# A change to a kernel

A Trainium2 kernel in raw Bass for eight cores. Each change is traced through the code before it is run; then its result is given, and at the end why.

## The inputs

From the reference program:

~~~python
kernel_name = 'mk_macaron_d1_jaxref_4096_70c49c'
~~~

The reference program's inputs, by name, type and shape, before any split over the cores:

~~~text
L0_attn_x: float32 [2, 4096, 4096]
L0_attn_Wq: float32 [4096, 4096]
L0_attn_Wk: float32 [128, 4096]
L0_attn_Wv: float32 [128, 4096]
L0_attn_Wo: float32 [4096, 4096]
L0_ffn_W_base: float32 [4096, 4096]
L0_ffn_b_base: float32 [4096]
L0_ffn_W_router: float32 [8, 4096]
L0_ffn_A: float32 [8, 16, 4096]
L0_ffn_B: float32 [8, 4096, 16]
~~~

## The kernel

This version passes the check below. Parts that the changes do not touch are left out, as marked.

~~~python
import numpy as np
import concourse.bass as bass
import concourse.mybir as mybir
from concourse.bass_utils import run_bass_kernel_spmd
from contextlib import ExitStack
F32 = mybir.dt.float32
BF16 = mybir.dt.bfloat16
AX = mybir.AxisListType
ALU = mybir.AluOpType
ACT = mybir.ActivationFunctionType
D = 4096
NC = 32
H = 32
DH = 128
OWN = 1024
EXT = 1536
NKC = EXT // 128
SCALE = 1.0 / float(np.sqrt(128.0))
EPS = 1e-5
AW = 56784
PE, ACE, DVE, POOL, SP = "tensor", "scalar", "vector", "gpsimd", "sync"
ENGS = (SP, POOL, ACE, DVE, PE)
class Prog:
    def __init__(self):
        self.ops = {e: [] for e in ENGS}
        self.cnt = {e: 0 for e in ENGS}
    def emit(self, e, fn, waits=(), inc=True):
        self.ops[e].append((fn, tuple(t for t in waits if t is not None), e if inc else None, 1))
        if inc:
            self.cnt[e] += 1
        return (e, self.cnt[e])
    def dma(self, e, sem, out, in_, waits=()):
        self.cnt.setdefault(sem, 0)
        self.cnt[sem] += 16
        self.ops[e].append((lambda q, o=out, i=in_: q.dma_start(out=o, in_=i),
                            tuple(t for t in waits if t is not None), sem, 16))
        return (sem, self.cnt[sem])
    def drain(self, e=DVE):
        self.ops[e].append((lambda v: v.drain(), (), None, 0))
    def now(self, e):
        return (e, self.cnt[e]) if self.cnt[e] else None
def resh(ap, shape):
    names = [chr(97 + i) for i in range(len(shape))]
    return ap.rearrange("p (" + " ".join(names) + ") -> p " + " ".join(names),
                        **{n: s for n, s in zip(names, shape)})
class Region:
    def __init__(self, t, off, words):
        self.t, self.off, self.end = t, off, off + words
    def f32(self, words, shape=None):
        o = self.off
        self.off += words
        assert self.off <= self.end, (self.off, self.end)
        ap = self.t[:, o:o + words]
        return resh(ap, shape) if shape else ap
    def bf16(self, n, shape=None):
        ap = self.f32((n + 1) // 2).bitcast(BF16)
        return resh(ap, shape) if shape else ap
    def sub(self, words):
        o = self.off
        self.off += words
        assert self.off <= self.end, (self.off, self.end)
        return Region(self.t, o, words)
    def again(self):
        return Region(self.t, self.off, self.end - self.off)
def build():
    nc = bass.Bass("TRN2", target_bir_lowering=False, dynamic_dma_scratch_size=2048)
    dt = lambda n, s, d=F32, k="ExternalInput": nc.dram_tensor(n, s, d, kind=k).ap()
    xp_h = dt("xp", [12, 128, NC * 128])
    xr_h = dt("xr", [3, NC, 128, 512])
    wb_h = dt("wb", [NC, 128, D])
# ... lines 71 to 75 left out
    wr_h = dt("wr", [128, NC * 8])
    bs_h = dt("bs", [128, D])
    bb_h = dt("bb", [128, NC])
    cos_h = dt("cosx", [3, 128, 512])
    sin_h = dt("sinx", [3, 128, 512])
    a01_h = dt("a01", [128, 16])
    vm_h = dt("vm", [128, NKC])
    eye_h = dt("eye", [128, 128])
    out_h = dt("out", [2, NC, 128, 512], F32, "ExternalOutput")
    x1h = dt("x1h", [3, NC, 128, 512], F32, "Internal")
    x2h = dt("x2h", [2, NC, 128, 512], F32, "Internal")
    ctx = ExitStack()
    E = ctx.enter_context
    arena = E(nc.sbuf_tensor("arena", [128, AW], F32))
    PS = E(nc.psum_tensor("PS", [128, 4096], F32))
    bank = lambda b: PS[:, b * 512:(b + 1) * 512]
    bankh = lambda b: PS[:, b * 512:(b + 1) * 512].bitcast(BF16)
    pr = Prog()
    root = Region(arena, 0, AW)
    cst = root.sub(1488)
    XCR = [root.sub(8192) for _ in range(3)]
    OR = root.sub(16384)
    WR = [root.sub(2048) for _ in range(3)]
    SGR = root.sub(4096)
    KVR = root.sub(4096)
    xc = [r.again().bf16(NC * 512, (NC, 512)) for r in XCR]
    wring = [r.bf16(NC * 128, (NC, 128)) for r in WR]
    stg_r = SGR.again()
    stg = [stg_r.f32(2048) for _ in range(2)]
    idb = cst.bf16(128)
    onesb = cst.bf16(128)
    onesf = cst.f32(128)
    one1 = cst.f32(1)
    eps1 = cst.f32(1)
    eps4 = cst.f32(1)
    bh = cst.f32(NC)
    vmf = cst.f32(NKC)
    vmb = cst.bf16(NKC)
    a01 = cst.f32(16)
    eyef = cst.f32(128)
    rst = cst.f32(NC * 8)
    ltm = cst.f32(32, (4, 8))
    eq1 = cst.f32(32, (4, 8))
    eq2 = cst.f32(32, (4, 8))
    msk = cst.f32(32, (4, 8))
    m1 = cst.f32(4)
    m2 = cst.f32(4)
    dm = cst.f32(4)
    p1 = cst.f32(4)
    p2 = cst.f32(4)
    rcol = cst.f32(4)
    hwt = cst.bf16(512)
    msb = [cst.f32(128) for _ in range(2)]
    o1 = OR.again()
    ring_r = o1.sub(4736)
    ring = [ring_r.again().f32(4608)[:, k * 512:(k + 1) * 512] for k in range(9)]
    f_ar = ring_r.bf16(NC * 136, (NC, 136))
    f_sq = ring_r.bf16(NC * 128, (NC, 128))
    f_hs = ring_r.f32(512)
    f1 = dict(ar=f_ar,
              acc1=o1.f32(1536), acc2=o1.f32(1536))
    bbr = o1.sub(2048)
    f1["bb"] = bbr.again().bf16(D)
    csr = [bbr.f32(512) for _ in range(4)]
    hwr = o1.sub(768)
    f1["hw"] = hwr.bf16(EXT)
    rhr = o1.sub(1536)
    f1["rh"] = rhr.again().f32(1536)
    tabh = [rhr.f32(512) for _ in range(2)]
    xsr = o1.sub(2048)
    f1["xs"] = [xsr.f32(512) for _ in range(4)]
    tmr = o1.sub(1024)
    f1["tmp"] = [tmr.f32(512) for _ in range(2)]
    sqr = o1.sub(1024)
    f1["sqs"] = [sqr.again().f32(1024)[:, k * 512:(k + 1) * 512] for k in range(2)]
    vTb = [sqr.bf16(512) for _ in range(2)]
    OT = OR.again().bf16(2 * H * 512, (2, H, 512))
    ring2 = [OR.again().f32(8192)[:, k * 512:(k + 1) * 512] for k in range(16)]
    x1r = XCR[1].again()
    f2 = dict(ar=x1r.bf16(NC * 136, (NC, 136)), bb=x1r.bf16(D),
              xs=[x1r.f32(512) for _ in range(4)], tmp=[x1r.f32(512) for _ in range(2)],
              hw=x1r.bf16(OWN))
    kv2 = KVR.again()
    f2.update(acc1=kv2.f32(1024), acc2=kv2.f32(1024), sqs=[kv2.f32(512) for _ in range(2)],
              rh=kv2.f32(1024))
    kvr = KVR.again()
    krb = kvr.bf16(EXT)
    vext = kvr.bf16(NKC * 130, (NKC, 130))
    tab = [[kvr.f32(512) for _ in range(2)] for _ in range(2)]
    att = XCR[2].again()
    sgb = [att.bf16(3072) for _ in range(2)]
    rt1 = [att.f32(512) for _ in range(2)]
    rt2 = [att.f32(512) for _ in range(2)]
    qrb = [att.bf16(512) for _ in range(2)]
    utm = [att.f32(128) for _ in range(4)]
    obf = [att.bf16(128) for _ in range(8)]
    usm = [att.f32(8) for _ in range(2)]
    x2v = XCR[2].again().f32(8192)
    xbuf = [KVR.again().f32(4096), x2v[:, 0:4096], x2v[:, 4096:8192], SGR.again().f32(4096)]
    pr.dma(SP, "cst", eyef, eye_h)
    pr.dma(SP, "cst", bh, bb_h)
    pr.dma(SP, "cst", vmf, vm_h)
    pr.dma(SP, "cst", a01, a01_h)
    c_cst = pr.dma(SP, "cst", rst, wr_h)
    pr.emit(DVE, lambda v: v.memset(onesb, 1.0 / D))
    pr.emit(DVE, lambda v: v.memset(onesf, 1.0 / D))
    pr.emit(DVE, lambda v: v.memset(one1, 1.0))
    pr.emit(DVE, lambda v: v.memset(eps1, EPS))
    c_set = pr.emit(DVE, lambda v: v.memset(eps4, 4.0 * EPS))
    pr.emit(DVE, lambda v: v.tensor_copy(idb, eyef), [c_cst])
    pr.emit(DVE, lambda v: v.tensor_copy(vmb, vmf))
    pr.drain()
    c_con = pr.emit(DVE, lambda v: v.tensor_scalar(bh, bh, 0.5, None, ALU.mult))
    stg_free = [None, None]
    stg_n = [0]
    def stage(src, dst, extra=None, parts=1):
        k = stg_n[0] % 2
        stg_n[0] += 1
        g = pr.dma(SP, "stg%d" % k, stg[k], src, [stg_free[k]])
        s3 = resh(stg[k], (16, 128))
        c = None
        for j in range(parts):
            n = 16 // parts
            c = pr.emit(ACE, lambda a, d=dst[:, j * n:(j + 1) * n, :], s=s3[:, j * n:(j + 1) * n, :]:
                        a.activation(d, s, ACT.Copy), [g, extra] if j == 0 else [])
        stg_free[k] = c
        return c
    wt_n = [0]
    wt_done = {}
    def wtile(src, parts=1, half=None, k=None):
        if half in (None, 0):
            k = wt_n[0]
            wt_n[0] += 1
            wt_done[k] = {"tok": [None, None]}
        w = wring[k % 3]
        free = wt_done[k - 3].get("end") if k >= 3 else None
        if k >= 3:
            assert free is not None, k
        for hf in ((0, 1) if half is None else (half,)):
            wt_done[k]["tok"][hf] = stage(src[:, hf * 2048:(hf + 1) * 2048],
                                          w[:, hf * 16:(hf + 1) * 16, :],
                                          free if hf == 0 else None, parts)
        return k
    g_n = [0]
    bank_free = {}
    def kpart(wk, rhs_t, rdy=(), stop=False, chunks=range(NC), g=None, per=None):
        w = wring[wk % 3]
        tk = wt_done[wk]["tok"]
        if g is None:
            g = g_n[0]
            g_n[0] += 1
        b = g % 4
        tok = None
        for n, c in enumerate(chunks):
            ws = []
            if n == 0:
                ws = [tk[0], bank_free.get(b)] + list(rdy)
            if c == 16:
                ws = ws + [tk[1]]
            fin = (n == len(chunks) - 1)
            tok = pr.emit(PE, lambda t, c=c, b=b, w=w, n=n, fin=fin, r=rhs_t: t.matmul(
                bank(b), w[:, c, :], r[:, c, :], start=(n == 0), stop=(fin and stop)), ws, fin)
            if per is not None:
                per(n)
        return g, tok
    ar_free = [None, None]
    def aphase_piece(f, xct, p, rdy, lo=None):
        b = 4 + p // 2
        o = (p % 2) * 256
        tok = None
        for c in range(NC):
            ws = list(rdy) + [ar_free[p // 2]] if c == 0 else []
            tok = pr.emit(PE, lambda t, c=c, b=b, o=o, p=p: t.matmul(
                bank(b)[:, o:o + 136], xct[:, c, p * 128:(p + 1) * 128], f["ar"][:, c, :],
                start=(c == 0), stop=(c == NC - 1)), ws, c == NC - 1)
        return tok
    gt = {"d": None, "a": None, "pe": None}
    def gating(f, t, a_tok, r_tok, b6_free):
        arv = resh(PS[:, 4 * 512:6 * 512], (4, 256))
        rh = f["rh"][:, t * 512:(t + 1) * 512]
        tok = None
        for p in range(4):
            tok = pr.emit(PE, lambda q, p=p: q.matmul(
                bank(6)[:, p:p + 1], rh[0:1, p * 128:(p + 1) * 128], one1[0:1, 0:1],
                start=True, stop=True), [r_tok, b6_free, c_set] if p == 0 else [], p == 3)
        rc = pr.emit(ACE, lambda a: a.activation(rcol, bank(6)[:, 0:4], ACT.Copy), [tok, gt["d"]])
        pr.emit(DVE, lambda v: v.tensor_copy(ltm, arv[:, :, 128:136]), [a_tok])
        pr.drain()
        pr.emit(DVE, lambda v: v.reduce_max(m1, ltm, axis=AX.X))
        pr.drain()
        b8 = lambda x: x.unsqueeze(2).broadcast_to([128, 4, 8])
        pr.emit(DVE, lambda v: v.tensor_tensor(eq1, ltm, b8(m1), ALU.is_equal))
        pr.drain()
        pr.emit(DVE, lambda v: v.scalar_tensor_tensor(msk, eq1, -1e30, ltm, ALU.mult, ALU.add))
        pr.drain()
        pr.emit(DVE, lambda v: v.reduce_max(m2, msk, axis=AX.X))
        pr.drain()
        pr.emit(DVE, lambda v: v.tensor_tensor(eq2, msk, b8(m2), ALU.is_equal))
        pr.emit(DVE, lambda v: v.tensor_tensor(dm, m1, m2, ALU.subtract))
        pr.drain()
        d = pr.emit(DVE, lambda v: v.tensor_tensor(dm, dm, rcol, ALU.mult), [rc])
        pr.emit(ACE, lambda a: a.activation(p1, dm, ACT.Sigmoid, scale=2.0), [d])
        s = pr.emit(ACE, lambda a: a.activation(p2, dm, ACT.Sigmoid, scale=-2.0))
        pr.emit(DVE, lambda v: v.scalar_tensor_tensor(eq1, eq1, 2.0, b8(p1), ALU.mult, ALU.mult), [s])
        pr.emit(DVE, lambda v: v.scalar_tensor_tensor(eq2, eq2, 2.0, b8(p2), ALU.mult, ALU.mult))
        pr.drain()
        pr.emit(DVE, lambda v: v.tensor_tensor(eq1, eq1, eq2, ALU.add))
        pr.drain()
        h4 = resh(hwt, (4, 8, 16))
        tok = None
        for p in range(4):
            tok = pr.emit(DVE, lambda v, p=p: v.tensor_tensor(
                h4[:, p], resh(arv[:, p, 0:128], (8, 16)),
                eq1[:, p, :].unsqueeze(2).broadcast_to([128, 8, 16]), ALU.mult), [gt["pe"]] if p == 0 else [])
        gt["d"] = tok
        tp = None
        for p in range(4):
            tp = pr.emit(PE, lambda q, p=p: q.transpose(
                bankh(4)[:, p * 128:(p + 1) * 128], hwt[:, p * 128:(p + 1) * 128], idb),
                [tok] if p == 0 else [], p == 3)
        gt["pe"] = tp
        hw = pr.emit(ACE, lambda a: a.activation(
            f["hw"][:, t * 512:(t + 1) * 512], bankh(4)[:, 0:512], ACT.Copy), [tp])
        ar_free[0], ar_free[1] = hw, tok
        return hw
    def bpart(f, of, t, g, hw_tok):
        return pr.emit(PE, lambda q, b=g % 4: q.matmul(
            bank(b), f["bb"][:, of * 128:(of + 1) * 128], f["hw"][:, t * 512:(t + 1) * 512],
            start=False, stop=True), [hw_tok])
    ev_n = [0]
    xs_ld = {}
    xs_free = [[] for _ in range(4)]
    st_tok = {}
    def load_xs(f, n, src, extra=()):
        k = n % 4
        xs_ld[n] = pr.dma(SP, "xs%d" % k, f["xs"][k], src, list(xs_free[k]) + list(extra))
    acc_tok = {}
    tmp_free = [None, None]
    sqs_free = [None, None]
    def evac(f, kind, of, t, g, mm, dst, stat=True):
        n = ev_n[0]
        ev_n[0] += 1
# ... lines 318 to 320 left out
        b = g % 4
        if kind == "ffn":
            tm = f["tmp"][j]
            e = pr.emit(DVE, lambda v: v.tensor_tensor(
                tm, bank(b), f["rh"][:, t * 512:(t + 1) * 512], ALU.mult), [mm, xs_ld[n]])
            pr.drain()
            ev = pr.emit(DVE, lambda v: v.scalar_tensor_tensor(
                xs, tm, bh[:, of:of + 1], xs, ALU.add, ALU.add))
        else:
            e = ev = pr.emit(DVE, lambda v: v.tensor_tensor(xs, bank(b), xs, ALU.add), [mm, xs_ld[n]])
        bank_free[b] = e
        st = pr.dma(POOL, "st%d" % k, dst, xs, [ev])
        st_tok[(kind, of, t)] = st
        free = [st]
        if stat:
            a1 = f["acc1"][:, t * 512:(t + 1) * 512]
            a2 = f["acc2"][:, t * 512:(t + 1) * 512]
            s = f["sqs"][j]
            sq = pr.emit(ACE, lambda a: a.activation(s, xs, ACT.Square), [ev, sqs_free[j]])
            p = pr.emit(POOL, lambda q: q.tensor_tensor(a1, a1, xs, ALU.add), [ev, acc_tok.get((f is f2, t))])
            q2 = pr.emit(POOL, lambda q: q.tensor_tensor(a2, a2, s, ALU.add), [sq])
            acc_tok[(f is f2, t)] = q2
            sqs_free[j] = q2
            acc_tok[t] = q2
            free += [p, sq]
        xs_free[k] = free
        return ev
    xp_ld = {}
    xb_free = [None] * 4
    A0 = {}
    def xslot(i):
        return i % 3 if i < 8 else (0, 3)[i % 2]
    def load_piece(i):
        k = xslot(i)
        ex = [xb_free[k]]
        if k == 3:
            ex += [stg_free[0], stg_free[1]]
        xp_ld[i] = pr.dma(SP, "xp%d" % k, xbuf[k], xp_h[i], ex)
    hs_free = [None]
    msb_free = [None, None]
    b6_free = [None]
    b7_free = [None]
    sq_free = [None]
    mean_tok = {}
    ctr_tok = {}
    var_tok = {}
    ap_tok = {}
    def piece_mean(i):
        x = xbuf[xslot(i)]
        pr.emit(POOL, lambda q: q.tensor_tensor(f_hs, x[:, 0:512], x[:, 512:1024], ALU.add),
                [xp_ld[i], hs_free[0]])
        tok = pr.now(POOL)
        for k in range(2, 8):
            tok = pr.emit(POOL, lambda q, k=k: q.tensor_tensor(
                f_hs, f_hs, x[:, k * 512:(k + 1) * 512], ALU.add), [tok])
        mm = None
        for k in range(4):
            mm = pr.emit(PE, lambda t, k=k: t.matmul(
                bank(6)[:, 0:128], onesf, f_hs[:, k * 128:(k + 1) * 128], start=(k == 0), stop=(k == 3)),
                [tok, b6_free[0], c_set] if k == 0 else [], k == 3)
        hs_free[0] = mm
        j = i % 2
        mean_tok[i] = b6_free[0] = pr.emit(ACE, lambda a: a.activation(
            msb[j], bank(6)[:, 0:128], ACT.Copy), [mm, msb_free[j]])
    def piece_center(i):
        t, p = i // 4, i % 4
        k = xslot(i)
        x = resh(xbuf[k], (NC, 128))
        o = xc[t][:, :, p * 128:(p + 1) * 128]
        ws = [mean_tok[i], xp_ld[i]]
        if i == 8:
            ws += [xb_free[1], xb_free[2]]
        ctr_tok[i] = xb_free[k] = msb_free[i % 2] = pr.emit(DVE, lambda v, j=i % 2: v.tensor_tensor(
            o, x, msb[j].unsqueeze(1).broadcast_to([128, NC, 128]), ALU.subtract), ws)
        if k == 3:
            stg_free[0] = stg_free[1] = ctr_tok[i]
    def piece_var(i):
        t, p = i // 4, i % 4
        o = xc[t][:, :, p * 128:(p + 1) * 128]
        sq = pr.emit(ACE, lambda a: a.activation(f_sq, o, ACT.Square), [ctr_tok[i], sq_free[0]])
        mm = None
        for c in range(NC):
            mm = pr.emit(PE, lambda q, c=c, p=p: q.matmul(
                bank(7)[:, p * 128:(p + 1) * 128], onesb, f_sq[:, c, :],
                start=(c == 0), stop=(c == NC - 1)),
                [sq, b7_free[0]] if c == 0 else [], c == NC - 1)
        sq_free[0] = mm
        var_tok[i] = mm
    def rchain(f, t, src, tok):
        rh = f["rh"][:, t * 512:(t + 1) * 512]
        s = pr.emit(ACE, lambda a: a.activation(rh, src, ACT.Sqrt, bias=eps4, scale=4.0), [tok, c_set])
        r = pr.emit(DVE, lambda v: v.reciprocal(rh, rh), [s])
        return s, r
    load_piece(0)
    pr.emit(ACE, lambda a: a.activation(f1["ar"][:, :, 128:136], resh(rst, (NC, 8)), ACT.Copy), [c_cst])
    stage(wa_h[:, 0:2048], f1["ar"][:, 0:16, 0:128])
    ar_tok = stage(wa_h[:, 2048:4096], f1["ar"][:, 16:32, 0:128])
    load_piece(1)
    load_piece(2)
    W = {}
    W[0] = wtile(wb_h[0])
    memz = pr.emit(DVE, lambda v: v.memset(f1["acc1"], 0.0))
    memz = pr.emit(DVE, lambda v: v.memset(f1["acc2"], 0.0))
    pr.ops[POOL].append((lambda q: q.drain(), (memz,), None, 0))
    def piece_work(i):
        piece_center(i)
        ap_tok[i] = aphase_piece(f1, xc[i // 4], i % 4, [ctr_tok[i], ar_tok])
        piece_var(i)
    LD_AFTER = {4: 7, 5: 9, 6: 8, 8: 10, 9: 11}
    bb_tok = [None]
    piece_mean(0)
    for i in range(4):
        if i + 1 < 8:
            piece_mean(i + 1) if i + 1 in xp_ld else None
        piece_work(i)
        if i == 0:
            load_piece(3)
            W[1] = wtile(wb_h[1])
        if i == 1:
            load_piece(4)
            W[2] = wtile(wb_h[2])
        if i == 2:
            load_piece(5)
            stage(bs_h[:, 0:2048], resh(f1["bb"], (NC, 128))[:, 0:16, :])
            bb_tok[0] = stage(bs_h[:, 2048:4096], resh(f1["bb"], (NC, 128))[:, 16:32, :])
        if i == 3:
            load_piece(6)
    hw_tok = {}
    def tile_gate(t):
        s, r = rchain(f1, t, bank(7), var_tok[4 * t + 3])
        b7_free[0] = s
        hw_tok[t] = gating(f1, t, ap_tok[4 * t + 3], r, b6_free[0])
        b6_free[0] = pr.now(ACE)
    order = [(of, t) for t in range(3) for of in range(3)]
    order += [(of, t) for of in range(3, 29) for t in range(3)]
    order += [(of, t) for t in (2, 0, 1) for of in range(29, 32)]
    pos = {ot: n for n, ot in enumerate(order)}
    def f1_load(n):
        if n < len(order):
            of, t = order[n]
            load_xs(f1, n, xr_h[t, of])
    for n in range(4):
        f1_load(n)
    pend = []
    def f1_k(of, t, rdy=()):
        g, tok = kpart(W[of], xc[t], rdy)
        pend.append((of, t, g))
        return tok
    def f1_b():
        of, t, g = pend.pop(0)
        mm = bpart(f1, of, t, g, hw_tok[t] if of < 3 else None)
        evac(f1, "ffn", of, t, g, mm, x1h[t, of])
        f1_load(pos[(of, t)] + 4)
        return mm
    for t in range(3):
        nxt = list(range(4 * t + 4, 4 * t + 8)) if t < 2 else []
        rdy = [ctr_tok[4 * t + 3], bb_tok[0]]
        for of in range(3):
            if of == 0:
                tile_gate(t)
            wt_done[W[of]]["end"] = f1_k(of, t, rdy)
            if nxt and of < 3:
                i = nxt.pop(0)
                if i not in mean_tok:
                    piece_mean(i)
                if i + 1 < 12 and i + 1 in xp_ld and i + 1 not in mean_tok:
                    piece_mean(i + 1)
                piece_work(i)
                if i in LD_AFTER:
                    load_piece(LD_AFTER[i])
        while pend:
            f1_b()
        while nxt:
            i = nxt.pop(0)
            if i not in mean_tok:
                piece_mean(i)
            if i + 1 < 12 and i + 1 in xp_ld and i + 1 not in mean_tok:
                piece_mean(i + 1)
            piece_work(i)
            if i in LD_AFTER:
                load_piece(LD_AFTER[i])
    W[3] = wtile(wb_h[3])
    for of in range(3, 29):
        if of + 1 < 32:
            W[of + 1] = wtile(wb_h[of + 1])
        for t in range(3):
            tok = f1_k(of, t)
            f1_b()
        wt_done[W[of]]["end"] = tok
    W[30] = wtile(wb_h[30])
    W[31] = wtile(wb_h[31])
    rg_ld = {}
    rg_free = {}
    def ring_load(rg, n, src, extra):
        k = n % len(rg)
        rg_ld[n] = pr.dma(SP, "rg%d" % k, rg[k], src, [rg_free.get(k)] + list(extra))
    def bstats(f, t, extra=()):
        a1 = f["acc1"][:, t * 512:(t + 1) * 512]
        a2 = f["acc2"][:, t * 512:(t + 1) * 512]
        k1 = pr.emit(PE, lambda q: q.matmul(bank(6), onesf, a1, start=True, stop=True),
                     [acc_tok[t], b6_free[0]])
        k2 = pr.emit(PE, lambda q: q.matmul(bank(7), onesf, a2, start=True, stop=True), [b7_free[0]])
        m = b6_free[0] = pr.emit(ACE, lambda a: a.activation(a1, bank(6), ACT.Copy), [k1])
        q = pr.emit(ACE, lambda a: a.activation(a2, a1, ACT.Square), [k2, m])
        v = b7_free[0] = pr.emit(DVE, lambda v: v.tensor_tensor(a2, bank(7), a2, ALU.subtract), [q])
        return m, v
    def bcenter(f, t, c, n, rg, dst, mean_tok_, pe_tok):
        k = n % len(rg)
        o = dst[:, c, :]
        rg_free[k] = pr.emit(DVE, lambda v: v.tensor_tensor(
            o, rg[k], f["acc1"][:, t * 512:(t + 1) * 512], ALU.subtract),
            [rg_ld[n], mean_tok_, pe_tok])
        return rg_free[k]
    x1_tiles = (2, 0, 1)
    x1_seq = [(t, c) for t in x1_tiles for c in range(NC)]
    x1_n = [0]
    ar_last = hw_tok[2]
    def x1_load(k):
        for _ in range(k):
            n = x1_n[0]
            if n >= len(x1_seq):
                return
            t, c = x1_seq[n]
            ring_load(ring, n, x1h[t, c], [st_tok[("ffn", c, t)], ar_last, ctr_tok[11], sq_free[0]])
            x1_n[0] += 1
    bm = {}
    bv = {}
    ctr2 = {}
    xdone = {}
    def x1_center(a, b):
        for n in range(a, b):
            t, c = x1_seq[n]
            ctr2[(t, c)] = bcenter(f1, t, c, n, ring, xc[t], bm[t], xdone[t])
            x1_load(1)
    for t in (2,):
        for of in range(29, 32):
            tok = f1_k(of, t)
            f1_b()
        xdone[t] = tok
    x1_load(9)
    for of in range(29, 32):
        tok = f1_k(of, 0)
        f1_b()
        if of == 29:
            bm[2], bv[2] = bstats(f1, 2)
        lo = (of - 29) * 11
        x1_center(lo, min(32, lo + 11))
    xdone[0] = tok
    Wk = Wv = None
    for of in range(29, 32):
        tok = f1_k(of, 1)
        f1_b()
        wt_done[W[of]]["end"] = tok
        if of == 29:
            bm[0], bv[0] = bstats(f1, 0)
            Wk = wtile(wk_h)
        if of == 30:
            Wv = wtile(wv_h)
        if of == 31:
            WQ = {0: wtile(wq_h[0])}
# ... lines 581 to 587 left out
    r2_tok = {}
    evac_end = pr.now(DVE)
    def tables(t, j):
        a2 = f1["acc2"][:, t * 512:(t + 1) * 512]
        cs = csr[2 * j:2 * j + 2]
        pr.dma(SP, "cs%d" % j, cs[0], cos_h[t], [f1_end, cs_free[j]])
# ... lines 594 to 602 left out
    st_all = [st_tok[("ffn", 31, t)] for t in range(3)] + [st_tok[("ffn", 30, 1)], st_tok[("ffn", 29, 1)]]
    def rope(src, tb, dst, t1, t2, eng, ws, wadd=()):
        pr.emit(DVE, lambda v: v.tensor_tensor(t1, src, tb[0], ALU.mult), ws)
        pr.emit(DVE, lambda v: v.tensor_tensor(t2[0:64], src[64:128], tb[1][0:64], ALU.mult))
        e = pr.emit(DVE, lambda v: v.tensor_tensor(t2[64:128], src[0:64], tb[1][64:128], ALU.mult))
        if eng == DVE:
            pr.drain()
        return e, pr.emit(eng, lambda v: v.tensor_tensor(dst, t1, t2, ALU.add), [e] + list(wadd))
# ... lines 611 to 617 left out
        tok = None
# ... lines 619 to 628 left out
    def k_evac(t, tb):
        b = kv_bank[t][0]
        e, k = rope(bank(b), tb, krb[:, t * 512:(t + 1) * 512], f1["tmp"][0], f1["tmp"][1], DVE,
                    [kv_pe[(t, 0)], xb_free[0]])
        kv_free[b] = e
        kv_ev[(t, 0)] = k
    vtp = {}
    b7v = [None]
    def v_evac(t):
        b = kv_bank[t][1]
        j = t % 2
        kv_free[b] = pr.emit(DVE, lambda v: v.tensor_tensor(
            vTb[j], bank(b), f1["acc2"][:, t * 512:(t + 1) * 512], ALU.mult),
            [kv_pe[(t, 1)], acc_tok[1], vtp.get(j)])
# ... lines 643 to 673 left out
    NU = 2 * H
# ... lines 675 to 685 left out
    kv_done = []
    def q_mm(u, per=None):
        h, hf = u // 2, u % 2
        w = wring[WQ[h] % 3]
        tk = wt_done[WQ[h]]["tok"]
        b = u % 2
        tok = None
# ... lines 693 to 705 left out
    def q_rope(u):
        j = u % 2
        e, k = rope(bank(j), tab[u % 2], qrb[j], rt1[j], rt2[j], POOL,
                    [q_pe[u], q_rb.get(u - 2), tab_tok[u % 2]] + kv_done, [sc_ev.get((u - 2, 5))])
        q_ev[u] = e
        q_rb[u] = k
    def ext_slot(e):
        return 8 + e if e < 2 else (e - 2 if e < 10 else e)
    SB = [(2,), (3,), (4,), (5,), (0, 1), (6, 7)]
    def s_col(j, p):
        if 2 <= j <= 5:
            return (j - 2) * 512 + p * 128
        if j < 2:
            return 2048 + j * 256 + p * 128
        return 2560 + (j - 6) * 256 + (p - 2) * 128
    def score(u, k):
        hf = u % 2
# ... lines 723 to 725 left out
        tok = None
# ... lines 727 to 739 left out
        hf = u % 2
        b = 5 + p % 2
        base = 2 * (p // 2)
        tok = None
# ... lines 744 to 756 left out
    def combine(u, p):
        hf = u % 2
        b = 5 + p % 2
        U = bank(b)
# ... lines 761 to 764 left out
        Q = hf * 4 + p
# ... lines 766 to 780 left out
    def trans(u):
        h, hf = u // 2, u % 2
        tp = None
        for p in range(4):
            tp = pr.emit(PE, lambda q, p=p: q.transpose(
                bankh(7)[:, p * 128:(p + 1) * 128], obf[(u % 2) * 4 + p], idb),
                [cmb[(u, 3)], o_ev.get(u - 1), b7v[0]] if p == 0 else [], p == 3)
        tp_pe[u] = tp
        o_ev[u] = pr.emit(ACE, lambda a: a.activation(OT[:, hf, h, :], bankh(7)[:, 0:512], ACT.Copy),
                          [tp] + o_ws)
    o_ws = []
    def slot(u, filler):
        if u < NU:
            q_rope(u)
        def per(c):
            if u >= 1 and u - 1 < NU:
                if c == 0:
# ... lines 798 to 813 left out
    SC_AT = [13, 15, 18, 23, 26, 29]
# ... lines 815 to 829 left out
    WT = {}
    wo_g = {}
    def wo_k(of, t, rdy=(), per=None, chunks=range(NC), g=None):
        return kpart(WT[of], OT[:, t], rdy, stop=True, chunks=chunks, g=g, per=per)
    for u in range(NU):
        h, hf = u // 2, u % 2
# ... lines 836 to 846 left out
    g_n[0] = 0
    def fill_a(per):
        rd = [o_ev[NU - 4], q_ev[NU - 2]]
        wo_g[(0, 0)] = kpart(WT[0], OT[:, 0], rd, stop=False, chunks=range(0, 31), g=0, per=per)
    slot(u, fill_a)
    def fill_b(per):
        rd = [o_ev[NU - 3], q_ev[NU - 1]]
        wo_g[(0, 1)] = kpart(WT[0], OT[:, 1], rd, stop=False, chunks=range(0, 31), g=1, per=per)
    slot(NU, fill_b)
    att_pe = av_end[NU - 1]
    def last_h(t, g, tok):
        return pr.emit(PE, lambda q: q.matmul(bank(g), wring[WT[0] % 3][:, 31, :], OT[:, t, 31, :],
                                              start=False, stop=True), [tok])
# ... lines 860 to 876 left out
    def wo_load(n):
        if n < len(worder):
            of, t = worder[n]
            load_xs(f2, n, x1h[t, of])
# ... lines 881 to 888 left out
    def wo_group(of, t):
        g, mm = wo_k(of, t, [sb_free[2], sb_free[3]] if g_n[0] < 4 else [])
        evac(f2, "wo", of, t, g, mm, x2h[t, of])
        wo_load(wpos[(of, t)] + 4)
        return mm
    wstart = True
    for of in range(1, 29):
        if of + 2 < 32:
            pass
        tok = None
# ... lines 899 to 925 left out
    for of in range(29, 32):
        tok = wo_group(of, 0)
    o0_done = tok
    b6_free[0] = kv_free[5]
    b7_free[0] = o_ev[NU - 1]
    b6_free[0] = cmb[(NU - 1, 3)]
# ... lines 932 to 938 left out
    def x2_load(k):
        for _ in range(k):
            n = x2_n[0]
            if n >= len(x2_seq):
                return
            t, c = x2_seq[n]
            ring_load(ring2, n, x2h[t, c], [st_tok[("wo", c, t)], o0_done])
            x2_n[0] += 1
    def x2_center(a, b):
        for n in range(a, b):
            t, c = x2_seq[n]
            ctr3[(t, c)] = bcenter(f2, t, c, n, ring2, xc3[t], bm2[t], tp_pe[NU - 1])
            x2_load(1)
# ... lines 952 to 954 left out
    WF = {}
    for of in range(29, 32):
        tok = wo_group(of, 1)
# ... lines 958 to 963 left out
    ar_free[0] = kv_free[4]
    ar_free[1] = cmb[(NU - 1, 2)]
    rchain_tok = {}
    hw2 = {}
    def rchain2(t):
        a2 = f2["acc2"][:, t * 512:(t + 1) * 512]
        s, r = rchain(f2, t, a2, bv2[t])
        rchain_tok[t] = r
# ... lines 972 to 975 left out
    def f2_load(n):
        if n < len(forder):
            of, t = forder[n]
            load_xs(f2, base_n + n, x2h[t, of], [st_tok[("wo", of, t)]])
    for n in range(4):
        f2_load(n)
    pend2 = []
    def f2_k(of, t, chase=False):
        g, tok = None, None
        if chase:
            w = wring[WF[of] % 3]
            tk = wt_done[WF[of]]["tok"]
            g = g_n[0]
            g_n[0] += 1
            b = g % 4
            for c in range(NC):
                ws = [ctr3[(t, c)]]
                if c == 0:
                    ws += [tk[0], bank_free.get(b)]
                if c == 16:
                    ws += [tk[1]]
                tok = pr.emit(PE, lambda q, c=c, b=b: q.matmul(
                    bank(b), w[:, c, :], xc3[t][:, c, :], start=(c == 0), stop=False), ws, c == NC - 1)
        else:
            g, tok = kpart(WF[of], xc3[t])
        pend2.append((of, t, g))
        return tok
    def f2_b():
        of, t, g = pend2.pop(0)
        mm = bpart(f2, of, t, g, hw2[t] if of < 3 else None)
        evac(f2, "ffn", of, t, g, mm, out_h[t, of], stat=False)
        f2_load(fpos[(of, t)] + 4)
        return mm
    f2_k(0, 0, True)
    bm2[1], bv2[1] = bstats(f2, 1)
    rchain2(0)
    x2_center(32, 42)
    f2_k(1, 0)
    for p in range(4):
        at = aphase_piece(f2, xc3[0], p, [ar2_tok])
    hw2[0] = None
    x2_center(42, 50)
    f2_k(2, 0)
    hw2[0] = gating(f2, 0, at, rchain_tok[0], b6_free[0])
    b6_free[0] = pr.now(ACE)
    rchain2(1)
    x2_center(50, 64)
    wt_done[WF[0]]["end"] = f2_k(0, 1, True)
    WF[3] = wtile(wb_h[3])
    for _ in range(3):
        f2_b()
    wt_done[WF[1]]["end"] = f2_k(1, 1)
    WF[4] = wtile(wb_h[4])
    for p in range(4):
        at = aphase_piece(f2, xc3[1], p, [])
    wt_done[WF[2]]["end"] = f2_k(2, 1)
    hw2[1] = gating(f2, 1, at, rchain_tok[1], b6_free[0])
    first3 = f2_k(3, 0)
    pend2.insert(0, pend2.pop())
    f2_b()
    for _ in range(3):
        f2_b()
    for of in range(3, 32):
        for t in range(2):
            if (of, t) == (3, 0):
                continue
            tok = f2_k(of, t)
            f2_b()
        wt_done[WF[of]]["end"] = tok
        if of + 2 < 32:
            WF[of + 2] = wtile(wb_h[of + 2])
    sems = {s: E(nc.semaphore("s_" + s)) for s in pr.cnt}
    finals = [("st%d" % k, pr.cnt["st%d" % k]) for k in range(4)]
    with nc.Block() as block:
        def mk(e):
            def run(eng):
                seen = {}
                for fn, waits, sem, by in pr.ops[e]:
                    for (we, wv) in waits:
                        if we == e and e in (PE, DVE):
                            continue
                        if wv > 0 and seen.get(we, -1) < wv:
                            eng.wait_ge(sems[we], wv)
                            seen[we] = wv
                    ins = fn(eng)
                    if sem is not None:
                        ins.then_inc(sems[sem], by)
                if e == POOL:
                    for s, v in finals:
                        eng.wait_ge(sems[s], v)
            return run
        block.sync(mk(SP))
        block.gpsimd(mk(POOL))
        block.scalar(mk(ACE))
        block.vector(mk(DVE))
        block.tensor(mk(PE))
    return nc, ctx
def _rope_tables(pos):
    inv = 1.0 / (10000.0 ** (np.arange(0, DH, 2, dtype=np.float32) / np.float32(DH)))
    f = np.outer(pos.astype(np.float32), inv)
    cos = np.zeros((len(pos), DH), dtype=np.float32)
    sin = np.zeros((len(pos), DH), dtype=np.float32)
    cos[:, 0::2] = np.cos(f); cos[:, 1::2] = np.cos(f)
    sin[:, 0::2] = np.sin(f); sin[:, 1::2] = np.sin(f)
    return cos, sin
def _tiles(w):
    o, i = w.shape
    return np.ascontiguousarray(
        w.reshape(o // 128, 128, i // 128, 128).transpose(0, 3, 2, 1)).reshape(o // 128, 128, i)
def kernel(L0_attn_x, L0_attn_Wq, L0_attn_Wk, L0_attn_Wv, L0_attn_Wo,
           L0_ffn_W_base, L0_ffn_b_base, L0_ffn_W_router, L0_ffn_A, L0_ffn_B):
    x = np.asarray(L0_attn_x, np.float32)
    B, S, _ = x.shape
# ... lines 1089 to 1099 left out
        bb=np.ascontiguousarray(f(L0_ffn_b_base).reshape(NC, 128).T),
# ... lines 1101 to 1148 left out
~~~

## The check

Each version is built for the chip and then run in the instruction-level simulator with its race detector on. The run must end, and the outputs must be finite and agree with the reference within bounds. A version can fail by a data race, a semaphore race, a deadlock, NaN or inf, wrong values, a read of memory that it has not written, or a refusal by the build. The simulator fills memory that was never written with NaN and refuses most reads of bytes that still belong to an earlier tile.

## Change 1, to the kernel above

~~~diff
--- before.py
+++ after.py
@@ -130,8 +130,8 @@
     ring_r = o1.sub(4736)
     ring = [ring_r.again().f32(4608)[:, k * 512:(k + 1) * 512] for k in range(9)]
     f_ar = ring_r.bf16(NC * 136, (NC, 136))
-    f_sq = ring_r.bf16(NC * 128, (NC, 128))
-    f_hs = ring_r.f32(512)
+    f_dg = ring_r.f32(512)
+    f_vc = ring_r.f32(4)
     f1 = dict(ar=f_ar,
               acc1=o1.f32(1536), acc2=o1.f32(1536))
     bbr = o1.sub(2048)
@@ -172,20 +172,11 @@
     usm = [att.f32(8) for _ in range(2)]
     x2v = XCR[2].again().f32(8192)
     xbuf = [KVR.again().f32(4096), x2v[:, 0:4096], x2v[:, 4096:8192], SGR.again().f32(4096)]
-    pr.dma(SP, "cst", eyef, eye_h)
-    pr.dma(SP, "cst", bh, bb_h)
-    pr.dma(SP, "cst", vmf, vm_h)
-    pr.dma(SP, "cst", a01, a01_h)
-    c_cst = pr.dma(SP, "cst", rst, wr_h)
     pr.emit(DVE, lambda v: v.memset(onesb, 1.0 / D))
     pr.emit(DVE, lambda v: v.memset(onesf, 1.0 / D))
     pr.emit(DVE, lambda v: v.memset(one1, 1.0))
     pr.emit(DVE, lambda v: v.memset(eps1, EPS))
     c_set = pr.emit(DVE, lambda v: v.memset(eps4, 4.0 * EPS))
-    pr.emit(DVE, lambda v: v.tensor_copy(idb, eyef), [c_cst])
-    pr.emit(DVE, lambda v: v.tensor_copy(vmb, vmf))
-    pr.drain()
-    c_con = pr.emit(DVE, lambda v: v.tensor_scalar(bh, bh, 0.5, None, ALU.mult))
     stg_free = [None, None]
     stg_n = [0]
     def stage(src, dst, extra=None, parts=1):
@@ -250,15 +241,16 @@
                 start=(c == 0), stop=(c == NC - 1)), ws, c == NC - 1)
         return tok
     gt = {"d": None, "a": None, "pe": None}
-    def gating(f, t, a_tok, r_tok, b6_free):
-        arv = resh(PS[:, 4 * 512:6 * 512], (4, 256))
+    def rcolumn(f, t, r_tok, b6_free):
         rh = f["rh"][:, t * 512:(t + 1) * 512]
         tok = None
         for p in range(4):
             tok = pr.emit(PE, lambda q, p=p: q.matmul(
                 bank(6)[:, p:p + 1], rh[0:1, p * 128:(p + 1) * 128], one1[0:1, 0:1],
                 start=True, stop=True), [r_tok, b6_free, c_set] if p == 0 else [], p == 3)
-        rc = pr.emit(ACE, lambda a: a.activation(rcol, bank(6)[:, 0:4], ACT.Copy), [tok, gt["d"]])
+        return pr.emit(ACE, lambda a: a.activation(rcol, bank(6)[:, 0:4], ACT.Copy), [tok, gt["d"]])
+    def gating(f, t, a_tok, rc):
+        arv = resh(PS[:, 4 * 512:6 * 512], (4, 256))
         pr.emit(DVE, lambda v: v.tensor_copy(ltm, arv[:, :, 128:136]), [a_tok])
         pr.drain()
         pr.emit(DVE, lambda v: v.reduce_max(m1, ltm, axis=AX.X))
@@ -288,6 +280,8 @@
                 h4[:, p], resh(arv[:, p, 0:128], (8, 16)),
                 eq1[:, p, :].unsqueeze(2).broadcast_to([128, 8, 16]), ALU.mult), [gt["pe"]] if p == 0 else [])
         gt["d"] = tok
+        return tok
+    def gtrans(f, t, tok):
         tp = None
         for p in range(4):
             tp = pr.emit(PE, lambda q, p=p: q.transpose(
@@ -347,110 +341,121 @@
         return ev
     xp_ld = {}
     xb_free = [None] * 4
-    A0 = {}
-    def xslot(i):
-        return i % 3 if i < 8 else (0, 3)[i % 2]
+    SLOT = (0, 1, 2, 0, 1, 2, 0, 1, 0, 3, 0, 3)
     def load_piece(i):
-        k = xslot(i)
-        ex = [xb_free[k]]
-        if k == 3:
-            ex += [stg_free[0], stg_free[1]]
-        xp_ld[i] = pr.dma(SP, "xp%d" % k, xbuf[k], xp_h[i], ex)
-    hs_free = [None]
+        k = SLOT[i]
+        for hf in range(2):
+            ex = [stg_free[hf]] if k == 3 else [xb_free[k]]
+            xp_ld[(i, hf)] = pr.dma(SP, "xp%d%s" % (k, "ab"[hf]), xbuf[k][:, hf * 2048:(hf + 1) * 2048],
+                                    xp_h[i][:, hf * 2048:(hf + 1) * 2048], ex)
     msb_free = [None, None]
     b6_free = [None]
     b7_free = [None]
-    sq_free = [None]
+    cast_tok = {}
     mean_tok = {}
     ctr_tok = {}
-    var_tok = {}
     ap_tok = {}
+    def xsl(i, hf=None):
+        t, p = i // 4, i % 4
+        cs = slice(0, NC) if hf is None else slice(hf * 16, hf * 16 + 16)
+        return xc[t][:, cs, p * 128:(p + 1) * 128]
+    def piece_cast(i):
+        k = SLOT[i]
+        for hf in range(2):
+            x = resh(xbuf[k], (NC, 128))[:, hf * 16:hf * 16 + 16, :]
+            cast_tok[(i, hf)] = pr.emit(ACE, lambda a, x=x, hf=hf: a.activation(xsl(i, hf), x, ACT.Copy),
+                                        [xp_ld[(i, hf)]] + ([xb_free[1], xb_free[2]] if i == 8 else []))
     def piece_mean(i):
-        x = xbuf[xslot(i)]
-        pr.emit(POOL, lambda q: q.tensor_tensor(f_hs, x[:, 0:512], x[:, 512:1024], ALU.add),
-                [xp_ld[i], hs_free[0]])
-        tok = pr.now(POOL)
-        for k in range(2, 8):
-            tok = pr.emit(POOL, lambda q, k=k: q.tensor_tensor(
-                f_hs, f_hs, x[:, k * 512:(k + 1) * 512], ALU.add), [tok])
         mm = None
-        for k in range(4):
-            mm = pr.emit(PE, lambda t, k=k: t.matmul(
-                bank(6)[:, 0:128], onesf, f_hs[:, k * 128:(k + 1) * 128], start=(k == 0), stop=(k == 3)),
-                [tok, b6_free[0], c_set] if k == 0 else [], k == 3)
-        hs_free[0] = mm
+        for c in range(NC):
+            ws = [cast_tok[(i, c // 16)]] if c % 16 == 0 else []
+            if c == 0:
+                ws += [b6_free[0], c_set]
+            mm = pr.emit(PE, lambda t, c=c: t.matmul(
+                bank(6)[:, 0:128], onesb, xsl(i)[:, c, :], start=(c == 0), stop=(c == NC - 1)), ws, c == NC - 1)
         j = i % 2
-        mean_tok[i] = b6_free[0] = pr.emit(ACE, lambda a: a.activation(
-            msb[j], bank(6)[:, 0:128], ACT.Copy), [mm, msb_free[j]])
-    def piece_center(i):
-        t, p = i // 4, i % 4
-        k = xslot(i)
-        x = resh(xbuf[k], (NC, 128))
-        o = xc[t][:, :, p * 128:(p + 1) * 128]
-        ws = [mean_tok[i], xp_ld[i]]
-        if i == 8:
-            ws += [xb_free[1], xb_free[2]]
-        ctr_tok[i] = xb_free[k] = msb_free[i % 2] = pr.emit(DVE, lambda v, j=i % 2: v.tensor_tensor(
-            o, x, msb[j].unsqueeze(1).broadcast_to([128, NC, 128]), ALU.subtract), ws)
+        mean_tok[i] = b6_free[0] = pr.emit(DVE, lambda v: v.tensor_copy(msb[j], bank(6)[:, 0:128]), [mm])
+        pr.drain()
+        k = SLOT[i]
+        ctr_tok[i] = xb_free[k] = pr.emit(DVE, lambda v: v.tensor_tensor(
+            xsl(i), resh(xbuf[k], (NC, 128)), msb[j].unsqueeze(1).broadcast_to([128, NC, 128]), ALU.subtract))
         if k == 3:
             stg_free[0] = stg_free[1] = ctr_tok[i]
-    def piece_var(i):
+    def piece_ag(i):
         t, p = i // 4, i % 4
-        o = xc[t][:, :, p * 128:(p + 1) * 128]
-        sq = pr.emit(ACE, lambda a: a.activation(f_sq, o, ACT.Square), [ctr_tok[i], sq_free[0]])
-        mm = None
+        b = 4 + p // 2
+        o = (p % 2) * 256
+        tok = None
         for c in range(NC):
-            mm = pr.emit(PE, lambda q, c=c, p=p: q.matmul(
-                bank(7)[:, p * 128:(p + 1) * 128], onesb, f_sq[:, c, :],
-                start=(c == 0), stop=(c == NC - 1)),
-                [sq, b7_free[0]] if c == 0 else [], c == NC - 1)
-        sq_free[0] = mm
-        var_tok[i] = mm
+            ws = [ctr_tok[i], ar_tok, ar_free[p // 2], b7_free[0]] if c == 0 else []
+            pr.emit(PE, lambda q, c=c: q.matmul(
+                bank(b)[:, o:o + 136], xsl(i)[:, c, :], f1["ar"][:, c, :],
+                start=(c == 0), stop=(c == NC - 1)), ws, False)
+            tok = pr.emit(PE, lambda q, c=c: q.matmul(
+                bank(7)[:, p * 128:(p + 1) * 128], xsl(i)[:, c, :], xsl(i)[:, c, :],
+                start=(c == 0), stop=(c == NC - 1)), [], c == NC - 1)
+        ap_tok[i] = tok
     def rchain(f, t, src, tok):
         rh = f["rh"][:, t * 512:(t + 1) * 512]
         s = pr.emit(ACE, lambda a: a.activation(rh, src, ACT.Sqrt, bias=eps4, scale=4.0), [tok, c_set])
         r = pr.emit(DVE, lambda v: v.reciprocal(rh, rh), [s])
+        pr.drain()
         return s, r
+    dg_free = [None]
+    hw_tok = {}
+    gate = {}
+    def gate_a(t):
+        G = resh(bank(7), (4, 128))
+        D4 = resh(f_dg, (4, 128))
+        d = b7_free[0] = pr.emit(DVE, lambda v: v.tensor_tensor(
+            D4, G, eyef.unsqueeze(1).broadcast_to([128, 4, 128]), ALU.mult), [ap_tok[4 * t + 3], dg_free[0]])
+        gate["dg"] = d
+        pr.drain()
+        vc = pr.emit(DVE, lambda v: v.reduce_sum(f_vc, D4, axis=AX.X))
+        sq = pr.emit(ACE, lambda a: a.activation(rcol, f_vc, ACT.Sqrt, bias=eps4, scale=4.0 / D), [vc, gt["d"]])
+        rc = pr.emit(DVE, lambda v: v.reciprocal(rcol, rcol), [sq])
+        pr.drain()
+        gate["hw"] = gating(f1, t, ap_tok[4 * t + 3], rc)
+    def gate_b(t):
+        mm = pr.emit(PE, lambda q: q.matmul(bank(6), onesf, f_dg, start=True, stop=True),
+                     [gate["dg"], b6_free[0]])
+        dg_free[0] = mm
+        s, r = rchain(f1, t, bank(6), mm)
+        b6_free[0] = s
     load_piece(0)
+    pr.dma(SP, "cst", eyef, eye_h)
+    pr.dma(SP, "cst", bh, bb_h)
+    pr.dma(SP, "cst", vmf, vm_h)
+    pr.dma(SP, "cst", a01, a01_h)
+    c_cst = pr.dma(SP, "cst", rst, wr_h)
+    piece_cast(0)
+    pr.emit(DVE, lambda v: v.tensor_copy(idb, eyef), [c_cst])
+    pr.emit(DVE, lambda v: v.tensor_copy(vmb, vmf))
+    pr.emit(DVE, lambda v: v.tensor_scalar(bh, bh, 0.5, None, ALU.mult))
+    memz = pr.emit(DVE, lambda v: v.memset(f1["acc1"], 0.0))
+    memz = pr.emit(DVE, lambda v: v.memset(f1["acc2"], 0.0))
+    pr.ops[POOL].append((lambda q: q.drain(), (memz,), None, 0))
+    W = {}
+    W[0] = wtile(wb_h[0])
+    piece_mean(0)
+    load_piece(1)
+    load_piece(2)
+    piece_cast(1)
+    piece_mean(1)
+    piece_cast(2)
+    piece_mean(2)
+    load_piece(3)
+    piece_cast(3)
+    piece_mean(3)
     pr.emit(ACE, lambda a: a.activation(f1["ar"][:, :, 128:136], resh(rst, (NC, 8)), ACT.Copy), [c_cst])
     stage(wa_h[:, 0:2048], f1["ar"][:, 0:16, 0:128])
     ar_tok = stage(wa_h[:, 2048:4096], f1["ar"][:, 16:32, 0:128])
-    load_piece(1)
-    load_piece(2)
-    W = {}
-    W[0] = wtile(wb_h[0])
-    memz = pr.emit(DVE, lambda v: v.memset(f1["acc1"], 0.0))
-    memz = pr.emit(DVE, lambda v: v.memset(f1["acc2"], 0.0))
-    pr.ops[POOL].append((lambda q: q.drain(), (memz,), None, 0))
-    def piece_work(i):
-        piece_center(i)
-        ap_tok[i] = aphase_piece(f1, xc[i // 4], i % 4, [ctr_tok[i], ar_tok])
-        piece_var(i)
-    LD_AFTER = {4: 7, 5: 9, 6: 8, 8: 10, 9: 11}
-    bb_tok = [None]
-    piece_mean(0)
-    for i in range(4):
-        if i + 1 < 8:
-            piece_mean(i + 1) if i + 1 in xp_ld else None
-        piece_work(i)
-        if i == 0:
-            load_piece(3)
-            W[1] = wtile(wb_h[1])
-        if i == 1:
-            load_piece(4)
-            W[2] = wtile(wb_h[2])
-        if i == 2:
-            load_piece(5)
-            stage(bs_h[:, 0:2048], resh(f1["bb"], (NC, 128))[:, 0:16, :])
-            bb_tok[0] = stage(bs_h[:, 2048:4096], resh(f1["bb"], (NC, 128))[:, 16:32, :])
-        if i == 3:
-            load_piece(6)
-    hw_tok = {}
-    def tile_gate(t):
-        s, r = rchain(f1, t, bank(7), var_tok[4 * t + 3])
-        b7_free[0] = s
-        hw_tok[t] = gating(f1, t, ap_tok[4 * t + 3], r, b6_free[0])
-        b6_free[0] = pr.now(ACE)
+    load_piece(4)
+    piece_cast(4)
+    W[1] = wtile(wb_h[1])
+    load_piece(5)
+    piece_cast(5)
+    W[2] = wtile(wb_h[2])
     order = [(of, t) for t in range(3) for of in range(3)]
     order += [(of, t) for of in range(3, 29) for t in range(3)]
     order += [(of, t) for t in (2, 0, 1) for of in range(29, 32)]
@@ -459,11 +464,9 @@
         if n < len(order):
             of, t = order[n]
             load_xs(f1, n, xr_h[t, of])
-    for n in range(4):
-        f1_load(n)
     pend = []
-    def f1_k(of, t, rdy=()):
-        g, tok = kpart(W[of], xc[t], rdy)
+    def f1_k(of, t, rdy=(), per=None):
+        g, tok = kpart(W[of], xc[t], rdy, per=per)
         pend.append((of, t, g))
         return tok
     def f1_b():
@@ -473,38 +476,58 @@
         f1_load(pos[(of, t)] + 4)
         return mm
     for t in range(3):
-        nxt = list(range(4 * t + 4, 4 * t + 8)) if t < 2 else []
-        rdy = [ctr_tok[4 * t + 3], bb_tok[0]]
-        for of in range(3):
-            if of == 0:
-                tile_gate(t)
-            wt_done[W[of]]["end"] = f1_k(of, t, rdy)
-            if nxt and of < 3:
-                i = nxt.pop(0)
-                if i not in mean_tok:
-                    piece_mean(i)
-                if i + 1 < 12 and i + 1 in xp_ld and i + 1 not in mean_tok:
-                    piece_mean(i + 1)
-                piece_work(i)
-                if i in LD_AFTER:
-                    load_piece(LD_AFTER[i])
-        while pend:
-            f1_b()
-        while nxt:
-            i = nxt.pop(0)
-            if i not in mean_tok:
-                piece_mean(i)
-            if i + 1 < 12 and i + 1 in xp_ld and i + 1 not in mean_tok:
-                piece_mean(i + 1)
-            piece_work(i)
-            if i in LD_AFTER:
-                load_piece(LD_AFTER[i])
+        n = 4 * t + 4
+        wt_done[W[0]]["end"] = f1_k(0, t, [ctr_tok[4 * t + 3]])
+        if t > 0:
+            for _ in range(3):
+                f1_b()
+        if t == 1:
+            piece_mean(n)
+            load_piece(10)
+        piece_ag(4 * t)
+        piece_ag(4 * t + 1)
+        if t == 0:
+            piece_mean(n)
+        wt_done[W[1]]["end"] = f1_k(1, t)
+        piece_ag(4 * t + 2)
+        piece_ag(4 * t + 3)
+        if t < 2:
+            piece_mean(n + 1)
+        if t == 1:
+            load_piece(11)
+            piece_cast(10)
+            piece_cast(11)
+        gate_a(t)
+        wt_done[W[2]]["end"] = f1_k(2, t, per=lambda c, t=t: gate_b(t) if c == 8 else None)
+        if t == 0:
+            load_piece(6)
+            piece_cast(6)
+            stage(bs_h[:, 0:2048], resh(f1["bb"], (NC, 128))[:, 0:16, :])
+            bb_tok = stage(bs_h[:, 2048:4096], resh(f1["bb"], (NC, 128))[:, 16:32, :])
+            load_piece(7)
+            piece_cast(7)
+            for n in range(4):
+                f1_load(n)
+        if t < 2:
+            piece_mean(4 * t + 6)
+        gtrans_t = gtrans(f1, t, gate["hw"])
+        hw_tok[t] = (ACE, max(gtrans_t[1], bb_tok[1]))
+        if t < 2:
+            piece_mean(4 * t + 7)
+        if t == 0:
+            for i in (8, 9):
+                load_piece(i)
+                piece_cast(i)
     W[3] = wtile(wb_h[3])
+    f1_k(3, 0)
+    for _ in range(3):
+        f1_b()
     for of in range(3, 29):
         if of + 1 < 32:
             W[of + 1] = wtile(wb_h[of + 1])
         for t in range(3):
-            tok = f1_k(of, t)
+            if (of, t) != (3, 0):
+                tok = f1_k(of, t)
             f1_b()
         wt_done[W[of]]["end"] = tok
     W[30] = wtile(wb_h[30])
@@ -541,7 +564,7 @@
             if n >= len(x1_seq):
                 return
             t, c = x1_seq[n]
-            ring_load(ring, n, x1h[t, c], [st_tok[("ffn", c, t)], ar_last, ctr_tok[11], sq_free[0]])
+            ring_load(ring, n, x1h[t, c], [st_tok[("ffn", c, t)], ar_last, dg_free[0]])
             x1_n[0] += 1
     bm = {}
     bv = {}
@@ -1016,8 +1039,9 @@
     hw2[0] = None
     x2_center(42, 50)
     f2_k(2, 0)
-    hw2[0] = gating(f2, 0, at, rchain_tok[0], b6_free[0])
-    b6_free[0] = pr.now(ACE)
+    rc2 = rcolumn(f2, 0, rchain_tok[0], b6_free[0])
+    b6_free[0] = rc2
+    hw2[0] = gtrans(f2, 0, gating(f2, 0, at, rc2))
     rchain2(1)
     x2_center(50, 64)
     wt_done[WF[0]]["end"] = f2_k(0, 1, True)
@@ -1029,7 +1053,9 @@
     for p in range(4):
         at = aphase_piece(f2, xc3[1], p, [])
     wt_done[WF[2]]["end"] = f2_k(2, 1)
-    hw2[1] = gating(f2, 1, at, rchain_tok[1], b6_free[0])
+    rc2 = rcolumn(f2, 1, rchain_tok[1], b6_free[0])
+    b6_free[0] = rc2
+    hw2[1] = gtrans(f2, 1, gating(f2, 1, at, rc2))
     first3 = f2_k(3, 0)
     pend2.insert(0, pend2.pop())
     f2_b()
~~~

### Trace

1. The hunks in order.
- `f_sq` and `f_hs` leave `ring_r`; `f_dg` (512 words) and `f_vc` (4) enter.
- The constant DMAs and their DVE consumers move later; `c_con` and one drain go.
- `gating` splits into `rcolumn`, `gating` and `gtrans`.
- Pieces get a table `SLOT`, half loads on `xp%da`/`xp%db`, an ACE cast into `xc`, a mean on PE into bank 6 and a DVE centre.
- `piece_ag` interleaves the A product (banks 4/5) with Gram products in bank 7.
- `gate_a` and `gate_b` replace `tile_gate`; `rchain` gains a drain.
- The prologue and the t loop are reordered; `f1_k(3, 0)` is hoisted.
- `x1_load` waits on `dg_free[0]` in place of `ctr_tok[11]` and `sq_free[0]`.
- Two f2 call sites use the split functions.

2. Space. `f_ar` takes 2176 words, then 512 and 4: 2692 of 4736. No other region grows. The four new half-load semaphore pairs are made from `pr.cnt` automatically.

3. Slot reuse, with `SLOT = (0, 1, 2, 0, 1, 2, 0, 1, 0, 3, 0, 3)`. Is each `xb_free` current when the load is built? Load 3 follows `piece_mean(0)`, so it holds ctr 0. Loads 4 and 5 hold ctr 1 and 2; load 6 holds ctr 3; load 7 holds ctr 4, since `piece_mean(4)` stands after `piece_ag(1)`. Load 8 comes after `piece_mean(7)` and holds ctr 6. Load 10 comes just after `piece_mean(8)`. A centre token also covers the cast's read of that slot: DVE's `[mm]` wait follows PE, whose c = 0 and c = 16 matmuls wait both cast halves.

4. Slot 3 is the pair of staging buffers. Load 9 waits `stg_free[hf]`, and half hf is exactly `stg[hf]`. The last stages before it are the two `bs_h` ones, and every stage group is even, so parity holds. No stage is built between load 9 and `W[3]`. Load 11 comes after `piece_mean(9)`, which sets both `stg_free` to ctr 9. `W[3]` waits ctr 11, set by `piece_mean(4 * t + 7)` at t = 1.

5. `xc[2]` shares bytes with slots 1 and 2. Can cast 8 destroy unread input? It waits `[xb_free[1], xb_free[2]]`, then ctr 7 and ctr 5, the last users of those slots. Casts 9 to 11 follow on ACE's strict FIFO.

6. Cast, mean, centre on the same bytes. ACE writes raw bf16; PE reads it after the cast waits; DVE copies bank 6 after `[mm]`, drains, then overwrites `xsl(i)`. The centre therefore follows the whole mean read. The drain covers `msb[j]`, a same-engine read after write, which the Trainium skill on VectorE warns is otherwise stale. The old `msb_free` wait went with the ACE writer; DVE now both writes and reads `msb`. Raw values are rounded only for the mean; the centre subtracts from fp32 `xbuf`, and 1/4096 is exact in bf16. Averaging 4096 roundings leaves a tiny error.

7. Bank 6 users alternate: mean matmuls wait `b6_free`, the DVE copy becomes the next free. `gate_b` waits it and leaves the ACE Sqrt token. The next mean waits that. `bstats` later starts from the last Sqrt. No two engines meet there.

8. Bank 7. Piece p writes columns p*128 onward with `start=(c == 0)`. The Trainium skill on PSUM says such a start clears the bits of the whole bank on its quadrants, so open groups would clash. Here each piece closes at c = 31 before the next opens, and the interleaved A matmuls go to bank 4 or 5. Within bank 4, pieces 0 and 1 are also sequential. DVE reads after `ap_tok[4t+3]`; the next tile's writes wait `b7_free` = that read.

9. Does the Gram route give the old variance? The diagonal of x^T x per piece, masked by `eyef`, sits in `f_dg`. `reduce_sum` gives one sum per token partition, and Sqrt with scale 4/D and bias 4 EPS, then reciprocal, gives the old `rcol`. `onesf` (1/D) times `f_dg` puts var over all partitions in token columns, so `rh` agrees. The multiply has one PSUM tensor operand, which is legal on VectorE.

10. Hazards on the small buffers. `f_dg` is rewritten after `dg_free` (the PE read). `f_vc` is rewritten on DVE after `rc` had waited `sq`. `rcol`: ACE write waits `vc`, DVE reciprocal waits `sq`, and a drain precedes `gating`. There the `rc` wait is a DVE token and is skipped, but the order and drains hold. In f2 `rc2` is an ACE token and is really waited.

11. Late binding: lambdas in `piece_mean` and `piece_ag` use per-call locals and bind `c=c`; `piece_cast` binds x and hf. `per=lambda c, t=t` binds t. The inner `for n in range(4)` overwrites n only after its last use in that trip. `bb_tok` is now a plain ACE token, and `max(gtrans_t[1], bb_tok[1])` compares two ACE counts.

12. Could the queues lock? ACE at t = 0: cast 5, W[2], gate Sqrt, the two Sigmoids, `gate_b` Sqrt, cast 6, bias stages, cast 7, hidden copy, cast 8, cast 9. Cast 7 needs ctr 4, built before `gate_a`. The hidden copy needs transposes that follow mean 6, which needs cast 6. Cast 8 needs ctr 7, which needs cast 7, earlier. On SP, load 8 waits ctr 6 with only unblocked `f1_load` 0 to 3 between load 7 and it. At t = 1 cast 10 needs ctr 8, whose PE work precedes it. No cycle appears.

13. Accumulator banks. t = 0 uses groups 0, 1, 2; t = 1 takes group 3 then pops three, so group 4 finds `bank_free[0]` set. t = 2 takes group 6 (bank 2), pops groups 3 to 5, then 7 and 8. `f1_k(3, 0)` is group 9, bank 1, freed by group 5. After three pops only (3, 0) is pending; the loop skips its k and pops it. Evacuation order equals `order`, so `xs_ld[n]` matches. `W[3]`'s free is `W[0]["end"]` from t = 2; `W[4]`, `W[5]` likewise exist.

14. Banks 4 and 5 between tiles: `piece_ag` waits `ar_free[p // 2]`, set by `gtrans` to the ACE copy (bank 4) and the last gating read (bank 5). The transposes wait that last read.

15. Ring overwrites `f_ar`, `f_dg`, `f_vc` in `x1_load`. `ar_last` is the hidden copy of t = 2, behind all of `gating` and thus behind `reduce_sum`, Sqrt and every read of `ar`; `dg_free[0]` covers the PE read. The dropped waits concerned buffers no longer there.

16. Moved constants: `eyef` and `bh` are waited through `c_cst` in the `idb` copy, ahead on DVE. `bh`'s scaling does not depend on the removed drain, and its readers come behind the drains of `piece_mean`. `onesb` is covered by `c_set` in the mean. POOL's drain still waits `memz`.

17. The lines left out (`tables`, `kv_mm`, `evac` and others) might name removed items; the printed ones do not. The riskiest new access is cast 8 over slots 1 and 2, closed by `[xb_free[1], xb_free[2]] if i == 8`. No fault was found, so the forecast is that the version passes.

Verdict before the run: it passes the check (chance of passing: 84 in 100).

### Result

The version passed the check. It also gave the right result on a Trainium2 chip.

## Why change 1 passed

A near version failed with a data race:

~~~text
RaceCondition: Single-core race (core 0)
READ(arena) without proper synchronization with prior op WRITE(arena) which is DVE instruction #103, but this READ is only synchronized with DVE instructions through #102.
Prior Instruction I-5224 : DVE Reciprocal out=[dt.float32@arena_set+37712:[[56784, 128], [1, 512]]] in=[dt.float32@arena_set+37712:[[56784, 128], [1, 512]]]  update:S[s_vector]++1
Current Instruction I-5227 : DVE TensorTensor out=[dt.float32@arena_set+40272:[[56784, 128], [1, 512]]] in=[dt.float32@PS_set+1024:[[4096, 128], [1, 512]], dt.float32@arena_set+37712:[[56784, 128], [1, 512]]] op=AluOpType.mult  update:S[s_vector]++1
~~~

From that version to this one:

~~~diff
--- before.py
+++ after.py
@@ -400,4 +400,5 @@
         s = pr.emit(ACE, lambda a: a.activation(rh, src, ACT.Sqrt, bias=eps4, scale=4.0), [tok, c_set])
         r = pr.emit(DVE, lambda v: v.reciprocal(rh, rh), [s])
+        pr.drain()
         return s, r
     dg_free = [None]
~~~

The weakest place is `rh` at t = 2. `gate_b(2)` is issued inside `f1_k(2, t, ...)`, and `rchain` ends with the DVE `reciprocal(rh, rh)`. At t = 0 and 1 a later `piece_mean` puts a `pr.drain()` before the first `evac` that reads that slice. At t = 2 the `if t < 2` guards drop those means. `gtrans`, `W[3]` and `f1_k(3, 0)` give DVE nothing, so the next DVE work is the first `evac`: `tm, bank(b), f["rh"][...]`.

The near version's message names this pair. Offset 37712 is `rhr` at 36688 plus 1024, the t = 2 slice; PS 1024 is bank 2, group 6; output 40272 is `tmp[0]`. The Reciprocal is #103 and the reader is synchronized only through #102.

`gate_b` drops the reciprocal's token `r`, the reader waits only `[mm, xs_ld[n]]`, and the builder would skip a direct DVE wait on a DVE token anyway (`if we == e and e in (PE, DVE): continue`). The reader's waits on other engines reach back only to DVE #102, so nothing orders the two in the near version; the added `pr.drain()` in `rchain` does. In the kernel before the change, `gating` followed `rchain` at once, and its drains stood between. The deciding rule comes from the message, and the Trainium skill on VectorE agrees: a same-engine read after write can return stale data. The near version on a chip: not run.

The trace in hindsight. The forecast was right. The trace did not close the real risk, though: step 1 notes "`rchain` gains a drain", and no later step follows `rh` from its reciprocal to the first `evac` of t = 2. Step 10 covers `f_dg`, `f_vc` and `rcol` but not `rh`, and step 17 ranks cast 8 as riskiest. Its slot, staging, bank 6, bank 7, queue-order and ring arguments recount correctly, and the pass leaves none of those doubts open in the simulator. Step 17 leaves the left-out lines unread, and no other step guesses at them.

To carry over. When a change splits a helper or reorders its calls in a builder that skips same-engine DVE waits, check on the last trip of each loop that an explicit drain, or a chain of waits through another engine, still stands between each DVE write and its first DVE reader, since drains that the old neighbours supplied may be gone.
